# A change to a kernel

A Trainium2 kernel in Tile. Each change is traced through the code before it is run; then its result is given, and at the end why.

## The kernel

This version passes the check below. Parts that the changes do not touch are left out, as marked.

~~~python
from contextlib import ExitStack
import concourse.bass as bass
import concourse.tile as tile
from concourse import mybir
from concourse.masks import make_identity, make_upper_triangular
from concourse._compat import with_exitstack
FP = mybir.dt.float32
I32 = mybir.dt.int32
BF = mybir.dt.bfloat16
AF = mybir.ActivationFunctionType
ALU = mybir.AluOpType
AX = mybir.AxisListType
@with_exitstack
def kernel_body(
    ctx: ExitStack,
    tc: tile.TileContext,
    x: bass.AP,
    w_qkva: bass.AP,
    gamma: bass.AP,
    router_w: bass.AP,
    w0: bass.AP,
    w1: bass.AP,
    wo: bass.AP,
    out: bass.AP,
):
    nc = tc.nc
    P = 128
    B, N, D = x.shape
    NE, _, H = w0.shape
    KC = D // P
    G, S = B, N
    CAP = (int(2.0 * S / NE) + 3) // 4 * 4
    NH = CAP // P
    U = 512
    UT = U // P
    UPG = S // U
    TPG = S // P
    NC_H = -(-H // P)
    HS = [min(P, H - c * P) for c in range(NC_H)]
    HF = H // P
    EPS = 1e-5
    GB = 2
    NB = G // GB
    T = GB * TPG
    UB = GB * UPG
    NS = -(-NC_H // 2)
    FRONT = UB + 2
    SQ = 32
    SW = [min(2 * P, H - s * 2 * P) for s in range(NS)]
    const = ctx.enter_context(tc.tile_pool(name="const", bufs=1))
    wpool = ctx.enter_context(tc.tile_pool(name="weights", bufs=5))
    pa = ctx.enter_context(tc.tile_pool(name="tokens", bufs=1))
    pg = ctx.enter_context(tc.tile_pool(name="gate", bufs=1))
    route = ctx.enter_context(tc.tile_pool(name="route", bufs=2))
    pb = ctx.enter_context(tc.tile_pool(name="experts", bufs=2))
    dram = ctx.enter_context(tc.tile_pool(name="dram", bufs=1, space=bass.MemoryType.DRAM))
    psum = ctx.enter_context(tc.tile_pool(name="psum", bufs=1, space=bass.MemoryType.PSUM))
    def bank(tag, name):
        return psum.tile([P, 512], FP, tag=tag, name=name, bufs=1)
    side = ["aside"]
    def ps_a(name):
        if len(side) > 1:
            side.append(side.pop(0))
        return bank(side[-1], name)
    picked = [None]
    def ps(name):
        return bank(picked[0], name) if picked[0] else ps_a(name)
    gam = const.tile([P, KC], FP, tag="gam", name="gam")
    nc.scalar.dma_start(gam, gamma.rearrange("(c p) -> p c", p=P))
    CT = 32
    wr = const.tile([P, KC, CT], FP, tag="wr", name="wr")
    nc.gpsimd.memset(wr, 0.0)
    nc.scalar.dma_start(wr[:, :, :NE], router_w.rearrange("(c p) e -> p c e", p=P))
    wq_sb = [pb.tile([P, 3, D], FP, tag="xc", name=f"wq_{i}", bufs=2) for i in range(2)]
    def load_x(u):
        b, hf = divmod(u, UPG)
        t = pa.tile([P, UT, D], FP, tag="xt", name=f"xt{u}", bufs=4)
        nc.sync.dma_start(t, x[b, hf * U : (hf + 1) * U, :].rearrange("(i p) d -> p i d", p=P))
        return t
    def load_w(b, e, s):
        lo, w = s * 2 * P, SW[s]
        a = wpool.tile([P, 2, KC, 2 * P], FP, tag="w01", name=f"w01_{b}_{e}_{s}", bufs=5)
        nc.sync.dma_start(a[:, 0, :, :w], w0[e, :, lo : lo + w].rearrange("(k p) h -> p k h", p=P))
        nc.sync.dma_start(a[:, 1, :, :w], w1[e, :, lo : lo + w].rearrange("(k p) h -> p k h", p=P))
        return a
    def load_wo(b, e, s):
        lo, w = s * 2 * P, SW[s]
        o = wpool.tile([P, 2, D], FP, tag="wo", name=f"wo_{b}_{e}_{s}")
        if w == 2 * P:
            nc.sync.dma_start(o, wo[e, lo : lo + w, :].rearrange("(c p) d -> p c d", p=P))
        else:
            nc.sync.dma_start(o[:w, 0, :], wo[e, lo : lo + w, :])
        return o
# ... lines 94 to 101 left out
    ident = const.tile([P, P], FP, tag="ident", name="ident")
    make_identity(nc, ident)
    before = const.tile([P, P], FP, tag="before", name="before")
    make_upper_triangular(nc, before, val=1.0, diag=False)
    nc.gpsimd.tensor_scalar(before, before, -1.0, None, ALU.add)
    ones = const.tile([P, P], FP, tag="ones", name="ones")
    nc.gpsimd.memset(ones, 1.0)
    slots = const.tile([P, CAP], BF, tag="slots", name="slots")
    nc.gpsimd.iota(slots, pattern=[[1, CAP]], base=0, channel_multiplier=0,
                   allow_small_or_imprecise_dtypes=True)
    desc = const.tile([P, NE], FP, tag="desc", name="desc")
    nc.gpsimd.iota(desc, pattern=[[-1, NE]], base=NE, channel_multiplier=0,
                   allow_small_or_imprecise_dtypes=True)
    rows = const.tile([P, 2, TPG], FP, tag="rows", name="rows")
# ... lines 116 to 119 left out
    on = const.tile([P, 2 * GB * NE * TPG], FP, tag="on", name="on")
    nc.gpsimd.memset(on, 1.0)
    nc.gpsimd.memset(on.rearrange("p (n j) -> p n j", j=TPG)[:, :, 0], 0.0)
    digits = const.tile([P, NE], FP, tag="digits", name="digits")
# ... lines 124 to 133 left out
    power = const.tile([P, 2, UT], FP, tag="power", name="power")
    nc.gpsimd.memset(power, -0.5)
    class Step:
        def __init__(self, key, parts, needs=(), weight=0, banks=0, lag=0.2, rank=0, then=()):
            self.key, self.parts, self.lag, self.rank = key, list(parts), lag, rank
            self.needs = [needs, *then]
            self.weight, self.banks, self.at, self.end = weight, banks, 0, 0.0
            self.far = None, 0
        def __call__(self):
            while self.at < len(self.parts):
                self.at += 1
                self.parts[self.at - 1][2]()
        @property
        def done(self):
            return self.at == len(self.parts)
    wT = const.tile([P, KC, 3 * D], FP, tag="wT", name="wT")
    def weight_step(k, half):
        at = {}
        def turn():
            at["pw"] = ps(f"pw_{k}_{half}")
            for c in range(3):
                nc.tensor.transpose(
                    at["pw"][:, c * P : (c + 1) * P], wq_sb[half][:, c, k * P : (k + 1) * P], ident,
                )
        def scale():
            nc.scalar.activation(
                wT[:, k, half * 3 * P : (half + 1) * 3 * P], at["pw"][:, : 3 * P],
                AF.Copy, scale=gam[:, k : k + 1],
            )
        return Step(("W", k, half), [("PE", 0.4, turn), ("ACT", 0.58, scale)], banks=1, rank=-1)
    xn_d = [dram.tile([S, D], FP, tag=f"xn{g}", name=f"xn{g}") for g in range(G)]
    y_d = [dram.tile([NE * CAP, D], FP, tag=f"y{g}", name=f"y{g}") for g in range(G)]
    x1_d = [dram.tile([U, D], FP, tag=f"x1{u}", name=f"x1{u}") for u in range(G * UPG)]
    logits, gates, yrow, tok = {}, {}, {}, {}
    def moments(t, src, nm, half):
        if half == 0:
            t["st"] = pa.tile([P, UT, 6], FP, tag="bst", name=f"bst_{nm}", bufs=3)
            t["mv"] = pa.tile([P, UT, 2], FP, tag="bmv", name=f"bmv_{nm}", bufs=8)
        for i in range(half * UT // 2, (half + 1) * UT // 2):
            nc.vector.bn_stats(t["st"][:, i, :], src[:, i, :])
            nc.vector.bn_aggr(t["mv"][:, i, :], t["st"][:, i, :])
    def roots(t, nm):
        k = 2 if nm[0] == "a" else 1
        r = t["r"] = pa.tile([P, k, UT], FP, tag=f"r{k}", name=f"r_{nm}", bufs=4)
        nc.gpsimd.tensor_scalar(r[:, 0, :], t["mv"][:, :, 1], EPS, None, ALU.add)
        if k == 2:
            nc.gpsimd.tensor_scalar(r[:, 1, :], t["mv"][:, :, 1], 1e-37, None, ALU.max)
        nc.gpsimd.tensor_tensor(r, r, power[:, :k, :], ALU.pow)
    def scale_rows(dst, src, mv, rs, half):
        for i in range(half * UT // 2, (half + 1) * UT // 2):
            nc.vector.tensor_scalar(
                dst[:, i, :], src[:, i, :], mv[:, i, 0:1], rs[:, i : i + 1],
                ALU.subtract, ALU.mult,
            )
    def to_channels(pt, src, k):
        for i in range(UT):
            nc.tensor.transpose(
                pt[:, i * P : (i + 1) * P], src[:, i, k * P : (k + 1) * P], ident
            )
    alone = [True]
    carry, last_choice = {}, {}
    def unit_steps(u):
# ... lines 196 to 198 left out
        def load():
            if u + 1 < G * UPG and u + 1 not in xts:
                xts[u + 1] = load_x(u + 1)
        def first_norm():
            r, mv = t["r"], t["mv"]
            sc = t["sc"] = pa.tile([P, UT], FP, tag="sc", name=f"sc_{u}", bufs=4)
            nc.vector.scalar_tensor_tensor(
                sc, r[:, 0, :], 1e12 * float(D) ** 0.5, r[:, 1, :], ALU.mult, ALU.min
            )
            t["h"] = pa.tile([P, UT, D], FP, tag="h", name=f"h_{u}")
            if alone[0]:
                t["off"] = pa.tile([P, UT], FP, tag="off", name=f"off_{u}", bufs=4)
                nc.vector.scalar_tensor_tensor(
                    t["off"], mv[:, :, 0], -1.0, sc, ALU.mult, ALU.mult
                )
        def first_rows(half):
            if "off" not in t:
                scale_rows(t["h"], xts[u], t["mv"], t["sc"], half)
                return
            for i in range(half * UT // 2, (half + 1) * UT // 2):
                nc.scalar.activation(
                    t["h"][:, i, :], xts[u][:, i, :], AF.Identity,
                    bias=t["off"][:, i : i + 1], scale=t["sc"][:, i : i + 1],
                )
        def h_channels(k):
            if "hT" not in t:
                t["hT"] = pa.tile([P, KC, U], FP, tag="hT", name=f"hT_{u}", bufs=2)
            t["ph", k] = ps(f"pt_h{u}_{k}")
            to_channels(t["ph", k], t["h"], k)
        def rows_to_memory():
            t["hd"] = dram.tile([U, D], FP, tag="h", name=f"hd_{u}", bufs=2)
            nc.sync.dma_start(t["hd"].rearrange("(i p) d -> p i d", p=P), t["h"])
        def squares_of(what):
            rows = t["hd"] if what == "h" else xn_d[b][hf * U : (hf + 1) * U, :]
            t["sq"] = pa.tile([P, KC, U // SQ, SQ], FP, tag="sqt", name=f"sq{what}_{u}", bufs=2)
            read_squares(t["sq"], rows)
        def turn_squares_of(what, k):
            if what + "T" not in t:
                t[what + "T"] = pa.tile(
                    [P, KC, U], FP, tag=what + "T", name=f"{what}T_{u}", bufs=2 if what == "h" else 1
                )
            nc.vector.transpose(t[what + "T"][:, k, :], t["sq"][:, k].rearrange("p t c -> p (t c)"))
        def project(c, nm):
            pp = t[nm, c] = ps(f"p{nm}_{u}_{c}")
            for k in range(KC):
                nc.tensor.matmul(
                    pp, lhsT=wT[:, k, c * P : (c + 1) * P], rhs=t["hT"][:, k, :],
                    start=(k == 0), stop=(k == KC - 1),
                )
        def gate_a(c):
            at = t["at", c] = pa.tile([P, U], FP, tag="at", name=f"at_{u}_{c}", bufs=2)
            nc.scalar.activation(at, t["a", 2 * KC + c], AF.Tanh, scale=0.5)
        def gate_half(c):
            nc.gpsimd.tensor_scalar(t["at", c], t["at", c], 0.5, 0.5, ALU.mult, ALU.add)
        def scan(c):
            y = t["y", c] = pa.tile([P, U], FP, tag=f"y{c}", name=f"y_{u}_{c}", bufs=1)
            first = 0.0 if hf == 0 else carry.pop((u - 1, c))
            nc.vector.tensor_tensor_scan(y, t["at", c], t["kv", KC + c], first, ALU.mult, ALU.add)
        def carry_on(c):
            if hf == 0:
                carry[u, c] = pa.tile([P, 1], FP, tag=f"carry{c}", name=f"carry_{u}_{c}", bufs=2)
                nc.gpsimd.tensor_copy(carry[u, c], t["y", c][:, U - 1 : U])
        def mix(c):
            if "oT" not in t:
                t["oT"] = pa.tile([P, KC, U], FP, tag="oT", name=f"oT_{u}")
            nc.vector.tensor_tensor(t["oT"][:, c, :], t["q", c], t["y", c], ALU.mult)
        def turn_back(j):
            po = t["po", j] = ps(f"po_{u}_{j}")
            for i in range(2):
                for c in range(KC):
                    nc.tensor.transpose(
                        po[:, i * D + c * P : i * D + (c + 1) * P],
                        t["oT"][:, c, (2 * j + i) * P : (2 * j + i + 1) * P],
                        ident,
                    )
        def to_tokens(j):
            xs = xts[u][:, 2 * j : 2 * j + 2, :].rearrange("p i d -> p (i d)")
            nc.vector.tensor_tensor(xs, t["po", j], xs, ALU.add)
        def keep_x1():
            nc.sync.dma_start(x1_d[u].rearrange("(i p) d -> p i d", p=P), xts[u])
        def second_norm(half):
            if half == 0:
                t["xn"] = pa.tile([P, UT, D], FP, tag="xn", name=f"xn_{u}", bufs=1)
            scale_rows(t["xn"], xts[u], t["mv"], t["r"][:, 0, :], half)
            if half == 1:
                xts.pop(u)
        def keep_xn():
            nc.sync.dma_start(
                xn_d[b][hf * U : (hf + 1) * U, :].rearrange("(i p) d -> p i d", p=P), t["xn"]
            )
        def x_channels(k):
            if "xnT" not in t:
                t["xnT"] = pa.tile([P, KC, U], FP, tag="xnT", name=f"xnT_{u}", bufs=1)
            t["px", k] = ps(f"pt_x{u}_{k}")
            to_channels(t["px", k], t["xn"], k)
        def router():
            if ub == 0:
                logits[blk] = route.tile([P, T, NE], FP, tag="logits", name=f"logits{blk}", bufs=1)
            pl = t["pl"] = ps(f"pl_{u}")
            for k in range(KC):
                for i in range(UT):
                    nc.tensor.matmul(
                        pl[i * CT : (i + 1) * CT, :P], lhsT=wr[:, k, :],
                        rhs=t["xnT"][:, k, i * P : (i + 1) * P], start=(k == 0),
                        stop=(k == KC - 1), tile_position=(0, i * CT), skip_group_check=True,
                    )
        def keep_scores():
            t["scores"] = t["xnT"][:, 0, :P]
            nc.scalar.copy(t["scores"], t["pl"][:, :P])
        def turn_scores():
            t["pl"] = ps(f"pt_l{u}")
            nc.tensor.transpose(t["pl"][:, :P], t["scores"], ident)
        def keep_logits():
            nc.scalar.copy(
                logits[blk][:, ub * UT : (ub + 1) * UT, :],
                t["pl"][:, :P].rearrange("p (i c) -> p i c", c=CT)[:, :, :NE],
            )
        rank = u if u < UB else 5 + u
        def step(key, parts, needs, weight, banks=0, then=()):
            parts = [(p[0], p[1], lambda p=p: p[2](*p[3:])) for p in parts]
            early = 1.5 if key[0] in ("moments", "rows", "hT") else 0.0
            return Step((*key, u), parts, needs, weight, banks, rank=rank - early, then=then)
        w, two = u - 1, range(2)
# ... lines 322 to 338 left out
        for c in two:
            mixer += [
                step(("a", c), [("PE", 1.73, project, 2 * KC + c, "a"), ("ACT", 0.6, gate_a, c),
                                ("POOL", 0.62, gate_half, c)],
                     [("hT", 0, u), ("hT", 1, u), ("W", 0, 1), ("W", 1, 1)], 6, 1, [[("scan", c, w)] + [("a", 0, u)][:c]]),
                step(("scan", c), [("PE", 1.73, project, KC + c, "kv"), ("DVE", 1.25, scan, c),
                                   ("POOL", 0.15, carry_on, c)],
                     [("hT", 0, u), ("hT", 1, u), ("W", 0, 0), ("W", 1, 0)], 13, 1,
# ... lines 347 to 374 left out
        after_mixer.insert(
            -2, step(("scores",), [("PE", 0.7, router), ("ACT", 0.3, keep_scores)],
                 [("xnT", 0, u), ("xnT", 1, u)] + ([("softmax", blk - 1, g) for g in two] if ub == 0 else []), 6, 1))
        if u >= FRONT:
            def far(f, key, pumps):
                f.far = (*key, u), pumps
                return f
            def squares(what, after):
                return [
                    far(step((what + " in",), [("SP", 3.0, squares_of, what)], (), 0), after, 1),
                    Step(None, []),
                ] + [far(step((what + "T", k), [("DVE", 0.6, turn_squares_of, what, k)], (), 6),
                         (what + " in",), 2) for k in two]
            i = next(i for i, f in enumerate(before_mixer) if f.key == ("hT", 0, u))
            before_mixer[i:] = [step(("h out",), [("SP", 0.4, rows_to_memory)], (), 0),
                                Step(None, [])] + squares("h", ("h out",))
            i = next(i for i, f in enumerate(after_mixer) if f.key == ("xnT", 0, u))
            after_mixer[i : i + 2] = squares("xn", ("normed", 1))
            for f in before_mixer + mixer + after_mixer:
                near = {("rows", 0): ("moments", 1), ("a", 0): ("hT", 1), ("scores",): ("xnT", 1)}
                if f.key and f.key[:-1] in near:
                    far(f, near[f.key[:-1]], 1)
        return before_mixer, mixer, after_mixer
    gate_tiles = {}
    def gate_steps(n, groups):
        V = nc.vector
# ... lines 401 to 405 left out
        def over_e(a):
            return a.unsqueeze(2).to_broadcast([P, nt, NE])
        def ten(tag, shape, dt=FP):
            if tag not in v:
                v[tag] = pg.tile(shape, dt, tag=tag, name=f"{tag}_{n}")
            return v[tag]
        def by_tile(tag, shape):
            a = ten(tag, shape)
            w[tag] = a[:, :, ts] if shape[1] == 2 else a[:, ts]
            return w[tag]
        def softmax():
            if n not in gates:
                gates[n] = route.tile([P, 2, T], FP, tag="gates", name=f"gates{n}", bufs=3)
                yrow[n] = route.tile([P, 2, T], I32, tag="yrow", name=f"yrow{n}", bufs=3)
                tok[n] = route.tile([P, GB, NH, NE], I32, tag="tok", name=f"tok{n}", bufs=2)
            L = logits[n][:, ts]
            raw = by_tile("raw", [P, T, NE])
            red = by_tile("red", [P, T])
            V.tensor_reduce(red, L, AX.X, ALU.max)
            tt(raw, L, over_e(red), ALU.subtract)
        def exps():
            nc.scalar.activation(w["raw"], w["raw"], AF.Exp)
        def softmax_sum():
            raw, red = w["raw"], w["red"]
            V.tensor_reduce(red, raw, AX.X, ALU.add)
            V.reciprocal(red, red)
            tt(raw, raw, over_e(red), ALU.mult)
        def top(r, half):
            raw = w["raw"]
            if r == 0 and half == 0:
                by_tile("gt", [P, 2, T])
                by_tile("ms", [P, 2, T])
# ... lines 438 to 451 left out
        def counts():
            first = ten("mt", [P, 2 * GB * NE * TPG])[:, : 2 * ng * NE * TPG]
            total = ten("mc", [P, 2 * GB * NE * TPG])[:, : 2 * ng * NE * TPG]
            by_expert = first.rearrange("p (r g e j) -> p r g j e", r=2, g=ng, e=NE)
            for g in range(ng):
                V.tensor_copy(by_expert[:, :, g], w["m"][:, :, g * TPG : (g + 1) * TPG, :])
            V.tensor_tensor_scan(total, on[:, : 2 * ng * NE * TPG], first, 0.0, ALU.mult, ALU.add)
            w["mc"] = total.rearrange("p (r g e j) -> p r g j e", r=2, g=ng, e=NE)
        k = 2 * nt * NE
        def positions():
            m, mc = w["m"], w["mc"]
            pos_ps = w["pos_ps"] = ps(f"pos_{n}_{g0}")
            for r in range(2):
                for g in range(ng):
                    cols = slice((r * ng + g) * TPG * NE, (r * ng + g + 1) * TPG * NE)
                    nc.tensor.matmul(pos_ps[:, cols], lhsT=before,
                                     rhs=m[:, r, g * TPG : (g + 1) * TPG, :].rearrange("p t e -> p (t e)"),
                                     start=True, stop=False)
                    nc.tensor.matmul(pos_ps[:, cols], lhsT=ones, rhs=mc[:, r, g], start=False, stop=True)
            nc.tensor.matmul(pos_ps[:, k : k + ng * NE], lhsT=ones, rhs=mc[:, 0, :, TPG - 1, :],
                             start=True, stop=True)
        def keep_positions():
            w["at"] = ten("at", [P, 2 * T * NE + GB * NE])[:, : k + ng * NE]
            nc.scalar.copy(w["at"], w["pos_ps"][:, : k + ng * NE])
        def full_experts():
            w["cnt"] = ten("cnt", [P, GB, NE])[:, gs]
            V.tensor_scalar(
                w["cnt"].rearrange("p g e -> p (g e)"), w["at"][:, k:], float(CAP), None, ALU.min
            )
        def places():
            m, cnt = w["m"], w["cnt"]
            pm = w["pm"] = v["mt"].rearrange("p (r t e) -> p r t e", r=2, e=NE)[:, :, :nt]
            pv = w["at"][:, :k].rearrange("p (r t e) -> p r t e", r=2, e=NE)
            tt(pm[:, 0], pv[:, 0], m[:, 0], ALU.mult)
            tt(
                pm[:, 1].rearrange("p (g j) e -> p g j e", g=ng),
                pv[:, 1].rearrange("p (g j) e -> p g j e", g=ng),
                cnt.unsqueeze(2).to_broadcast([P, ng, TPG, NE]),
                ALU.add,
            )
            tt(pm[:, 1], pm[:, 1], m[:, 1], ALU.mult)
        def kept():
            pos = by_tile("pos", [P, 2, T])
            V.tensor_reduce(pos, w["pm"], AX.X, ALU.add)
            keep = by_tile("keep", [P, 2, T])
            V.tensor_scalar(keep, pos, float(CAP), None, ALU.is_lt)
            tt(pos, pos, keep, ALU.mult)
        def output_places():
# ... lines 500 to 503 left out
            if n == NB - 1:
# ... lines 505 to 510 left out
                last_pos = route.tile([P, T], FP, tag="last_pos", name="last_pos", bufs=1)
                last_gate = route.tile([P, T], FP, tag="last_gate", name="last_gate", bufs=1)
# ... lines 513 to 517 left out
                tt(row, g7, p7, ALU.mult)
            else:
                tt(row, ms, pos, ALU.add)
        def slot_tokens():
            m, keep = w["m"], w["keep"]
            if "tn" not in v:
                nc.gpsimd.memset(ten("tn", [P, (2 * T + 1) * 2 * NE], BF), 0.0)
            tn = v["tn"][:, : 2 * T * 2 * NE].rearrange("p (r t k e) -> p r t k e", r=2, t=T, k=2)[:, :, ts]
# ... lines 526 to 538 left out
        def one_hot(gl, part):
            pos = w["pos"]
            for q in range(part * 4, part * 4 + 4):
                r, j = divmod(q, TPG)
                t = (gl - g0) * TPG + j
                at = pg.tile([P, CAP], BF, tag="oneh", name=f"oneh_{n}_{gl}_{q}", bufs=16)
                eng = nc.gpsimd if ng < GB and part == 3 else V
                eng.tensor_scalar(at, slots, pos[:, r, t : t + 1], None, ALU.is_equal)
                hot[gl, q] = at
        def tokens(gl, part):
            if part == 0:
                w["ptok"] = ps(f"ptok_{n}_{gl}")
            for q in range(part * 4, part * 4 + 4):
                r, j = divmod(q, TPG)
                first = (r * T + gl * TPG + j) * 2 * NE
                at = (q % 4) * CT
                nc.tensor.matmul(
                    w["ptok"][at : at + CT, :CAP], lhsT=v["tn"][:, first : first + CT],
                    rhs=hot.pop((gl, q)), start=(part == 0), stop=(part == 3),
                    tile_position=(0, at), skip_group_check=True,
                )
        def keep_digits():
            w["digits"] = ten("mt", [P, 2 * GB * NE * TPG])[:, :CAP]
            nc.scalar.copy(w["digits"], w["ptok"][:, :CAP])
        def table(gl):
            w["ptok"] = ps(f"ptab_{n}_{gl}")
            for hh in range(NH):
                nc.tensor.matmul(
                    w["ptok"][:, hh * NE : (hh + 1) * NE],
                    lhsT=w["digits"][:, hh * P : (hh + 1) * P], rhs=digits, start=True, stop=True,
                )
        def keep_table(gl):
            V.tensor_copy(
                tok[n][:, gl].rearrange("p h e -> p (h e)"), w["ptok"][:, : NH * NE]
            )
        made = []
        def step(key, parts, weight, banks=0, needs=(), then=(), rank=-2 + 5.5 * (g0 == 0)):
            made.append(Step((key, n, g0), parts, list(needs) or [made[-1].key], weight, banks,
                             rank=rank, then=then))
# ... lines 578 to 591 left out
        for gl in groups:
            hots = [(f"one_hot{gl}{q}", n, g0) for q in range(4)]
            for q in range(4):
                at = ("POOL", 1.4) if ng < GB and q == 3 else ("DVE", 0.84)
                step(hots[q][0], [(*at, lambda gl=gl, q=q: one_hot(gl, q))], 13, needs=[("kept", n, g0)])
            step(f"tokens{gl}",
# ... lines 598 to 605 left out
    def combine_steps(n):
        xs, rows_of, spare = {}, {}, []
        def spare_rows():
            r = []
            for pool, tag, k in ((pb, "xc", 2), (pa, "h", 1), (pa, "oT", 1), (pb, "sq", 1),
                                 (pa, "sqt", 2)):
                for i in range(k):
                    t = pool.tile([P, UT, D], FP, tag=tag, name=f"far_{tag}_{i}", bufs=k)
                    r += [t[:, q, :] for q in range(UT)]
            return r + [
                pb.tile([P, D], FP, tag="yg", name=f"far_yg_{i}", bufs=4) for i in range(4)
            ]
        def fetch(u, i):
            b, hf = divmod(u, UPG)
            if i == 0:
                if n == NB - 1:
                    xs[u] = pa.tile([P, UT, D], FP, tag="xt", name=f"xc{u}", bufs=4)
                    late_rows[u] = xs[u]
                    if u == n * UB:
                        spare.extend(spare_rows())
                else:
                    xs[u] = pb.tile([P, UT, D], FP, tag="xc", name=f"xc{u}", bufs=2)
# ... lines 628 to 631 left out
            for r in range(2):
                if n == NB - 1:
                    yg = spare.pop(0)
                else:
                    yg = pb.tile([P, D], FP, tag="yg", name=f"yg_{u}_{i}_{r}", bufs=4)
# ... lines 637 to 641 left out
        def add(u, i, vector=True):
            b, hf = divmod(u, UPG)
            t = (u - n * UB) * UT + i
            for r, yg in enumerate(rows_of.pop((u, i))):
                gate, row = gates[n][:, r, t : t + 1], xs[u][:, i, :]
                if vector:
                    nc.vector.scalar_tensor_tensor(row, yg, gate, row, ALU.mult, ALU.add)
                else:
                    nc.gpsimd.tensor_scalar(yg, yg, gate, None, ALU.mult)
                    nc.gpsimd.tensor_tensor(row, row, yg, ALU.add)
            if i == UT - 1 and n < NB - 1:
                nc.sync.dma_start(
                    out[b, hf * U : (hf + 1) * U, :].rearrange("(i p) d -> p i d", p=P),
# ... lines 655 to 659 left out
    def last_expert_steps():
        lo = (NB - 1) * UB
        def by_token(u, j):
            at = pa.tile([P, 2, CAP], FP, tag="at", name=f"sent_{u}_{j}", bufs=2)
            for i in range(2):
                t = (u - lo) * UT + 2 * j + i
                nc.vector.tensor_scalar(
                    at[:, i, :], slots, last_choice["pos"][:, t : t + 1], last_choice["gate"][:, t : t + 1],
                    ALU.is_equal, ALU.mult,
                )
            places_of[u, j] = at
        def by_slot(u, j):
            if j == 0:
                places_of[u] = pa.tile(
# ... lines 674 to 689 left out
    def add_last_expert(u, ot):
        b, hf = divmod(u, UPG)
        for j in range(2):
            pc = bank(("z0", "z1", "pb", "aside")[(2 * u + j) % 4], f"pc_{u}_{j}")
            for i in range(2):
                for hh in range(NH):
# ... lines 696 to 700 left out
            xs = late_rows[u][:, 2 * j : 2 * j + 2, :].rearrange("p i d -> p (i d)")
            nc.vector.tensor_tensor(xs, pc, xs, ALU.add)
            r0 = hf * U + j * 2 * P
            nc.sync.dma_start(
                out[b, r0 : r0 + 2 * P, :].rearrange("(i p) d -> p i d", p=P),
                late_rows[u][:, 2 * j : 2 * j + 2, :],
            )
    units = [(n, e) for n in range(NB) for e in range(NE)]
    sets = [(n, e, s) for n, e in units for s in range(NS)]
    w01, wos, sums, inputs, cols, tbs, rows_d, squares = {}, {}, {}, {}, {}, {}, {}, {}
    def gather_unit(n, e, groups=range(GB)):
        if (n, e) not in inputs:
            inputs[n, e] = pb.tile([P, UT, D], FP, tag="xg", name=f"xg_{n}_{e}", bufs=1)
        for gl, hh in [(gl, hh) for gl in groups for hh in range(NH)]:
            nc.gpsimd.indirect_dma_start(
                out=inputs[n, e][:, gl * NH + hh, :], out_offset=None, in_=xn_d[n * GB + gl][:, :],
                in_offset=bass.IndirectOffsetOnAxis(ap=tok[n][:, gl, hh, e : e + 1], axis=0),
            )
    def input_step(n, e, k):
        at = {}
        def turn():
            if (n, e) not in cols:
                cols[n, e] = pb.tile([P, KC, GB, CAP], FP, tag="xT", name=f"xT_{n}_{e}")
            at["pt"] = ps(f"px_{n}_{e}_{k}")
            for q in range(UT):
                nc.tensor.transpose(
                    at["pt"][:, q * P : (q + 1) * P], inputs[n, e][:, q, k * P : (k + 1) * P], ident
                )
        def keep():
            nc.scalar.copy(cols[n, e][:, k, :, :].rearrange("p g s -> p (g s)"), at["pt"])
        return Step(("px", k), [("PE", 0.44, turn), ("ACT", 0.59, keep)],
                    [("gather", g) for g in range(GB)], banks=1, rank=-2)
    def by_turner(n, e):
        return e > 0 and (n, e) != units[1]
    def rows_out(n, e):
        rows_d[n, e] = dram.tile([GB * CAP, D], FP, tag="rows", name=f"rows_{n}_{e}", bufs=2)
        nc.sync.dma_start(
            rows_d[n, e].rearrange("(q p) d -> p q d", p=P), inputs.pop((n, e))
        )
    def read_squares(dst, rows):
        by = rows.rearrange("(t p) (k a c) -> a p k t c", p=SQ, k=KC, c=SQ)
        for a in range(P // SQ):
            nc.sync.dma_start(dst[a * SQ : (a + 1) * SQ], by[a])
    def squares_in(n, e):
        squares[n, e] = pb.tile([P, KC, GB * CAP // SQ, SQ], FP, tag="sq", name=f"sq_{n}_{e}", bufs=1)
        read_squares(squares[n, e], rows_d.pop((n, e)))
    def turn_squares(n, e, k):
        if (n, e) not in cols:
            cols[n, e] = pb.tile([P, KC, GB, CAP], FP, tag="xT", name=f"xT_{n}_{e}")
        nc.vector.transpose(
            cols[n, e][:, k].rearrange("p g s -> p (g s)"),
            squares[n, e][:, k].rearrange("p t c -> p (t c)"),
        )
    def column_sums(n, e, half):
        xT = cols[n, e]
        b11, b12, b21, b22 = xT[:, 0, 0], xT[:, 0, 1], xT[:, 1, 0], xT[:, 1, 1]
        if half == 0:
            tbs[n, e] = pb.tile([P, 4, CAP], FP, tag="tb", name=f"tb_{n}_{e}")
        tb = tbs[n, e]
        t1, t3, t2, t4 = (tb[:, i, :] for i in range(4))
        V = nc.vector
        if half == 0:
            V.tensor_tensor(tb[:, :2, :], xT[:, :, 1], xT[:, 0], ALU.subtract)
            return
        V.tensor_tensor(t2, b22, t1, ALU.subtract)
        V.tensor_tensor(t4, b21, t2, ALU.subtract)
        cols[n, e] = b11, b21, b22, t1, t2, t3, t4
    def row_sums(j):
        n, e, s = sets[j]
        w = SW[s]
        (a11, a12), (a21, a22) = [[w01[j][:, r, k, :w] for k in range(KC)] for r in range(2)]
        sb = pb.tile([P, 4, 2 * P], FP, tag="sb", name=f"sb_{n}_{e}_{s}")
        s1, s2, s3, s4 = (sb[:, i, :w] for i in range(4))
        eng = nc.vector if j >= len(sets) - NS + 2 else nc.gpsimd
        eng.tensor_tensor(s1, a21, a22, ALU.add)
        eng.tensor_tensor(s2, s1, a11, ALU.subtract)
        eng.tensor_tensor(s3, a11, a21, ALU.subtract)
        eng.tensor_tensor(s4, a12, s2, ALU.subtract)
        sums[j] = a11, a12, a22, s1, s2, s3, s4
    osums = {}
    def plain(n, e):
        return n == NB - 1 and e >= NE - 2
    def out_sums(j):
        n, e, s = sets[j]
        if s == NS - 1 or plain(n, e):
            return
        a11, a12, a21, a22 = [
            wos[j][:, k, i * P : (i + 1) * P] for i in range(2) for k in range(2)
        ]
        so = pb.tile([P, 4, P], FP, tag="so", name=f"so_{n}_{e}_{s}", bufs=2)
        s1, s2, s3, s4 = (so[:, i, :] for i in range(4))
        eng = nc.gpsimd
        eng.tensor_tensor(s1, a21, a22, ALU.add)
        eng.tensor_tensor(s2, s1, a11, ALU.subtract)
        eng.tensor_tensor(s3, a11, a21, ALU.subtract)
        eng.tensor_tensor(s4, a12, s2, ALU.subtract)
        osums[j] = a11, a12, a22, s1, s2, s3, s4
    class Set:
        def __init__(self, j):
            self.j = j
            self.n, self.e, self.s = sets[j]
            self.nq = min(2, NC_H - 2 * self.s)
            self.hs = HS[2 * self.s]
            self.wide = slice(0, self.nq * CAP)
            self.a = sums.pop(j)
            self.b = cols[self.n, self.e]
        def mm(self, ps, a, b, first):
            hs = self.hs
            for i in range(self.nq):
                nc.tensor.matmul(
                    ps[:hs, i * CAP : (i + 1) * CAP], lhsT=a[:, i * hs : (i + 1) * hs], rhs=b,
                    start=first and i == 0, stop=True, skip_group_check=True,
                )
        def ten(self, tag, nm, bufs):
            t = pb.tile([P, 2 * CAP], FP, tag=tag, name=f"{nm}_{self.n}_{self.e}_{self.s}", bufs=bufs)
            return t[: self.hs, self.wide]
        def cut(self, ps):
            return ps[: self.hs, self.wide]
    ys = {}
    def keep_output(n, e, gl, ps):
        ot = pb.tile([P, NH, D], FP, tag="ot", name=f"ot_{n}_{e}_{gl}")
        nc.scalar.copy(ot.rearrange("p h d -> p (h d)"), ps)
        if (n, e) == units[-1]:
            ys[gl] = ot
            return
        store_output(n, e, gl, ot)
    def store_output(n, e, gl, ot):
        nc.sync.dma_start(
            y_d[n * GB + gl][e * CAP : (e + 1) * CAP, :].rearrange("(h p) d -> p h d", p=P), ot
        )
    def outputs(st, part):
        gl, hh = divmod(part, 2)
        n, e, s, hs = st.n, st.e, st.s, st.hs
        if part % 2 == 0 and s == 0:
            ys[n, e, gl] = bank(f"y{gl}", f"py_{n}_{e}_{gl}")
        po = ys[n, e, gl]
        for i in range(st.nq):
            nc.tensor.matmul(
                po[:, hh * D : (hh + 1) * D],
                lhsT=st.hid[:hs, gl, i, hh * P : (hh + 1) * P], rhs=wos[st.j][:hs, i, :],
                start=(s == 0 and hh == 0 and i == 0), stop=True, skip_group_check=True,
            )
        if part % 2 == 1 and s == NS - 1:
            keep_output(n, e, gl, ys.pop((n, e, gl)))
    ACC = {"p1": (0, 0), "p6": (0, 1), "p2": (1, 0), "p3": (1, 1), "p7": (2, 0), "p5": (2, 1),
           "p4": (3, 0), "x": (3, 1)}
    def add_product(st, name, lhsT, rhs):
        n, e = st.n, st.e
        i, half = ACC[name]
        fresh = (n, e, i) not in ys
        if fresh:
            ys[n, e, i] = bank(f"y{i}", f"acc_{n}_{e}_{i}")
        nc.tensor.matmul(
            ys[n, e, i][:, half * CAP : (half + 1) * CAP], lhsT=lhsT, rhs=rhs,
            start=fresh, stop=True, skip_group_check=True,
        )
    def hid_sums(st, half):
        b11, b12, b21, b22 = [st.hid[:, g, k, :] for k in range(2) for g in range(2)]
        V = nc.vector
        if half == 0:
            st.tw = pb.tile([P, 4, CAP], FP, tag="tw", name=f"tw_{st.n}_{st.e}_{st.s}", bufs=2)
            V.tensor_tensor(st.tw[:, :2, :], st.hid[:, 1], st.hid[:, :, 0], ALU.subtract)
            return
        t1, t3, t2, t4 = (st.tw[:, i, :] for i in range(4))
        V.tensor_tensor(t2, b22, t1, ALU.subtract)
        V.tensor_tensor(t4, b21, t2, ALU.subtract)
        st.t = t1, t2, t3, t4
    def out_work(st):
        if plain(st.n, st.e):
            return [lambda q=q: outputs(st, q) for q in range(4)]
        if st.s == NS - 1:
            def one(name, g, i):
                hs = st.hs
                add_product(st, name, wos[st.j][:hs, 0, i * P : (i + 1) * P], st.hid[:hs, g, 0, :])
# ... lines 875 to 884 left out
    def join_outputs(n, e, part):
        V = nc.vector
        acc = {k: ys[n, e, i] for k, (i, half) in ACC.items()}
        halves = [acc[k].rearrange("p (h s) -> p h s", h=2) for k in ("p1", "p2", "p7", "p4")]
        if part == 0:
            u = yts["u"] = pb.tile([P, 3, CAP], FP, tag="u", name=f"u_{n}_{e}", bufs=1)
# ... lines 891 to 894 left out
        if part == 1:
            yt = yts[n, e] = pb.tile([P, 2, GB, CAP], FP, tag="yT", name=f"yT_{n}_{e}", bufs=1)
            V.tensor_tensor(yt[:, :, 0, :], yts["u"][:, 0::2, :], halves[1], ALU.add)
            return
        u, yt = yts.pop("u"), yts[n, e]
        V.tensor_tensor(
            yt[:, :, 1, :], u[:, 1:3, :],
            halves[2][:, 1:2, :].to_broadcast([P, 2, CAP]), ALU.add,
        )
        V.tensor_tensor(yt[:, :, 1, :], yt[:, :, 1, :], halves[3], ALU.add)
        for i in range(4):
            ys.pop((n, e, i))
    def turn_outputs(n, e, gl):
        yq = pb.tile([P, 2, CAP // SQ, SQ], FP, tag="ot", name=f"yq_{n}_{e}_{gl}")
        nc.vector.transpose(
            yq, yts[n, e][:, :, gl, :].rearrange("p i (t s) -> p i t s", s=SQ)
        )
        rows = y_d[n * GB + gl][e * CAP : (e + 1) * CAP, :].rearrange(
            "(t p) (i a c) -> a p i t c", p=SQ, i=2, c=SQ
        )
        for a in range(P // SQ):
            nc.sync.dma_start(rows[a], yq[a * SQ : (a + 1) * SQ])
        if gl == GB - 1:
            yts.pop((n, e))
    def first_sum(st):
        st.c12 = st.ten("cg", "c12", 3)
        nc.vector.tensor_tensor(st.c12, st.snap1, st.cut(st.pb), ALU.add)
    def first_gate(st):
        nc.scalar.activation(st.c12, st.c12, AF.Gelu_apprx_tanh)
    def second_gate(st):
        h22 = st.h2[: st.hs, 1, st.wide]
        nc.vector.tensor_tensor(h22, h22, st.c12, ALU.mult)
    def run_set(j, last, due, pump, between):
        V, A = nc.vector, nc.scalar
        st = Set(j)
        a11, a12, a22, s1, s2, s3, s4 = st.a
        b11, b21, b22, t1, t2, t3, t4 = st.b
        nm = f"{st.n}_{st.e}_{st.s}"
        z, p_b = bank(f"z{j % 2}", f"z_{nm}"), bank("pb", f"pb_{nm}")
        st.pb = p_b
        st.hid = pb.tile([P, GB, 2, CAP], FP, tag="hid", name=f"hid_{nm}", bufs=3)
        st.h2 = st.hid.rearrange("p g c s -> p g (c s)")
        zz = st.cut(z)
        work = [f for o in due for f in out_work(o)]
        summed = last and last.s < NS - 1 and not plain(last.n, last.e)
        joined = units[units.index((st.n, st.e)) - 1] if st.s == 1 and j > NS else None
        if joined and plain(*joined):
            joined = None
        if st.s == 1:
            shares = [1, 1, 0, 2, 0]
        elif len(due) > 1:
            shares = [1, 1, 2, 2, 2]
        elif due and plain(due[0].n, due[0].e):
            shares = [1, 0, 1, 1, 1]
        else:
            shares = [0, 2, 1, 3, 1] if st.s == 2 else [2, 0, 1, 3, 1]
        def products():
            for _ in range(min(len(work), shares.pop(0))):
                work.pop(0)()
        st.mm(z, a11, b11, True)
        snap0 = st.ten("snap", "sn0", 4)
        A.copy(snap0, zz)
        if last:
            first_gate(last)
        products()
        spare = f"z{1 - j % 2}"
        p_a = bank(spare, f"pa_{nm}")
        st.mm(p_a, a12, b21, True)
        c11 = st.ten("cg", "c11", 3)
        V.tensor_tensor(c11, snap0, st.cut(p_a), ALU.add)
        if last:
            second_gate(last)
        products()
        st.mm(z, s2, t2, False)
        st.snap1 = st.ten("snap", "sn1", 4)
        A.copy(st.snap1, zz)
        if joined:
            join_outputs(*joined, 0)
        products()
        st.mm(p_b, s1, t1, True)
        st.mm(z, s3, t3, False)
        snap2 = st.ten("snap", "sn2", 4)
        paces[0] = A.copy(snap2, zz)
        A.activation(c11, c11, AF.Gelu_apprx_tanh)
        V.tensor_tensor(st.h2[: st.hs, 1, st.wide], snap2, st.cut(p_b), ALU.add)
        if joined:
            join_outputs(*joined, 1)
        elif summed:
            hid_sums(last, 0)
        products()
        side[:] = [spare, "aside"]
        pump()
        side[:] = ["aside", spare]
        between()
        side[:] = ["aside"]
        st.mm(z, a22, t4, False)
        V.tensor_tensor(st.h2[: st.hs, 0, st.wide], zz, c11, ALU.mult)
        if joined:
            join_outputs(*joined, 2)
        products()
        st.mm(p_b, s4, b22, False)
        first_sum(st)
        if joined:
            hid_sums(last, 0)
        if summed:
            hid_sums(last, 1)
        pump()
        return st
    def blend(*lists):
        order = [((i + 0.5) / len(a), k, f) for k, a in enumerate(lists) for i, f in enumerate(a)]
        return [f for _, _, f in sorted(order, key=lambda x: x[:2])]
    def front():
        made = [weight_step(k, half) for half in (1, 0) for k in range(KC)]
        for u in range(FRONT):
            made += [f for part in units_of[u] for f in part if f.parts]
        for g in range(GB):
            made += [f for f in gate_steps(0, [g]) if f.parts]
            made.append(Step(("gather", g), [("POOL", 2.5, lambda g=g: gather_unit(0, 0, [g]))],
                             [(f"table{g}", 0, g)] + [("normed", 1, UPG * g + i) for i in range(UPG)]
                             + [("gather", 0)][:g], lag=3.0, rank=-2 + 5.5 * (g == 0)))
        made += [input_step(0, 0, k) for k in range(KC)]
        made += [Step(("columns", half), [("DVE", 0.76, lambda half=half: column_sums(0, 0, half))],
                      [("px", 0), ("px", 1), ("columns", 0)][: 2 + half], rank=-2) for half in range(2)]
        made.append(Step(("row sums",), [("POOL", 3.0, lambda: row_sums(0))], [("hT", 0, UB - 1)], rank=4.5))
        made = [f for f in made if f.key != ("load", 0)]
        by_key = {f.key: f for f in made}
# ... lines 1021 to 1024 left out
        def ready(f):
            on = f.parts[f.at][0]
            t = f.end + 0.2 if f.at else 5.0 if f.key[0] in ("W", "moments") else 0.0
            for k in f.needs[f.at] if f.at < len(f.needs) else ():
                if k in by_key:
                    if not by_key[k].done:
                        return None
                    o = by_key[k]
                    t = max(t, o.end + (o.lag if o.lag > 0.2 or o.parts[-1][0] != on else 0.0))
            if f.banks and not f.at:
                if not bank_free:
                    return None
                t = max(t, min(bank_free.values()))
            return t
        while not all(f.done for f in goal):
            now = []
            for i, f in enumerate(made):
                if not f.done:
                    t = ready(f)
                    if t is not None:
                        now.append((max(t, engine[f.parts[f.at][0]]), f.rank, i, f))
            first = min(now, key=lambda c: c[:3])
            on, us, _ = first[3].parts[first[3].at]
            wait = first[0] + max(0.2, 0.4 * us)
            at, _, _, f = min(
                (c for c in now if c[3].parts[c[3].at][0] == on and c[0] <= wait), key=lambda c: c[1:3]
            )
            _, us, run = f.parts[f.at]
            if f.banks and f.at == 0:
                held[f.key] = min(bank_free, key=bank_free.get)
                del bank_free[held[f.key]]
# ... lines 1056 to 1058 left out
            f.end = engine[on] = at + us
            if f.done and f.banks:
                bank_free[held[f.key]] = f.end + 0.2
        for f in made:
# ... lines 1063 to 1066 left out
    def blend(*lists):
        order = [((i + 0.5) / len(a), k, f) for k, a in enumerate(lists) for i, f in enumerate(a)]
        return [f for _, _, f in sorted(order, key=lambda x: x[:2])]
    def token_steps():
        lists, steps, gate = [], [], []
        for u in range(UB, G * UPG + 1):
            now = [units_of[u][1]] if u < G * UPG else []
            if u > UB:
                now.append(units_of[u - 1][2])
            else:
                steps += units_of[u][0]
            if u + 1 < G * UPG:
# ... lines 1079 to 1082 left out
            if gate:
                lists.append(steps)
                steps, gate = [], []
            if u > UB and u % UB == 0:
                gate = gate_steps(u // UB - 1, list(range(GB)))
        lists.append(steps + gate)
        return [[f for f in a if f.parts == [] or not f.done] for a in lists]
    AHEAD = 4
    def load_set(j):
        if j < len(sets):
            w01[j] = load_w(*sets[j])
    def load_out(j):
        if 0 <= j < len(sets):
            wos[j] = load_wo(*sets[j])
# ... lines 1097 to 1104 left out
    def due_in(st):
        if plain(st.n, st.e):
            return max(st.j + 1, len(sets) - 2 * NS + 2)
        return st.j + 2
    PUMPS = 2 * NE * NS
    with tc.manual_schedule():
        last, pending, late = None, [], [[] for _ in range(UB)]
        for n in range(NB):
            plan = {}
            load = [12 * (k % (2 * NS) in (2, 3)) + 7 * (k % (2 * NS) in (4, 5, 7, 8, 9, 10))
                    for k in range(PUMPS)]
            def at_pump(k, f, w=0):
                plan.setdefault(k, []).append(f)
                load[k] += w
            if n > 0:
                for i, (fetch, add) in enumerate(combine_steps(n - 1)):
                    at_pump(13 + i * 14 // 3, fetch)
                    at_pump(15 + i * 14 // 3, add, 11)
            if n + 1 < NB:
# ... lines 1124 to 1126 left out
                for k in range(PUMPS - 8):
                    done += load[k]
                    free = 1
                    while steps and done + steps[0].weight / 2 <= share * (k + 1):
                        key, pumps = steps[0].far
                        if k < placed.get(key, -pumps) + pumps:
# ... lines 1133 to 1137 left out
                        placed[steps[0].key] = k
                        at_pump(k, steps.pop(0))
                for f in steps:
                    at_pump(PUMPS - 8, f)
                at_pump(PUMPS - 7, lambda n=n: gather_unit(n + 1, 0))
            if n == NB - 1:
                for i, f in enumerate(last_expert_steps()):
                    at_pump(8 + 2 * i, f)
                for i, (fetch, add) in enumerate(combine_steps(n)):
                    k = PUMPS - 2 * NS + 2 + i * 10 // 16
                    at_pump(k, lambda fetch=fetch: paced(fetch))
                    if k + 5 < PUMPS - 2:
                        at_pump(k + 5, add)
                    else:
                        late[i // UT].append(add)
            def paced(f):
                with tc.issue_after(paces[0].ins):
                    f()
            at = [0]
            def pump():
                for f in plan.pop(at[0], []):
                    f()
                j, half = at[0] // 2 + n * NE * NS, at[0] % 2
                e, s = at[0] // (2 * NS), j % NS
                nxt = (n, e + 1) if e + 1 < NE else (n + 1, 0)
                later = (n, e + 2) if e + 2 < NE else (n + 1, 1)
                if half == 0:
                    if j == 0:
                        gather_unit(0, 1)
                    if s == NS - 1 and e + 2 != NE and later in units:
                        gather_unit(*later)
                if nxt in units:
                    if by_turner(*nxt):
                        for k, f in enumerate((rows_out, squares_in)):
                            if (s, half) == (k, 1):
                                f(*nxt)
                        if (s, half) in ((3, 1), (4, 0)):
                            turn_squares(*nxt, 1 - half)
                    if s == (4, 5)[1 - half]:
                        column_sums(*nxt, 1 - half)
                before = (n, e - 1) if e > 0 else (n - 1, NE - 1)
                if s == 2 and before in yts:
                    turn_outputs(*before, half)
                at[0] += 1
            def between():
                q = at[0] // 2
                e, s = q // NS, q % NS
                nxt = (n, e + 1) if e + 1 < NE else (n + 1, 0)
                slots = (3, 4)
                if nxt in units and not by_turner(*nxt):
                    for k in range(KC):
                        if s == slots[k]:
                            input_step(*nxt, k)()
            for j in range(n * NE * NS, (n + 1) * NE * NS):
                if j + 1 < len(sets):
                    row_sums(j + 1)
                if j > 0:
                    out_sums(j - 1)
                due = [o for o in pending if due_in(o) <= j]
                pending = pending[len(due):]
                last = run_set(j, last, due, pump, between)
                pending.append(last)
                load_set(j + AHEAD)
                load_out(j + AHEAD - 1)
        first_gate(last)
        second_gate(last)
        for o in pending:
            for part in range(4):
                outputs(o, part)
        for i, u in enumerate(range((NB - 1) * UB, NB * UB)):
            for q, f in enumerate(late[i]):
                f(vector=q % 2 == 0)
            add_last_expert(u, ys[u // UPG - (NB - 1) * GB])
_INS = ['L0_attn_x', 'L0_attn_w_qkva', 'L0_attn_gamma', 'L0_ffn_router_w',
        'L0_ffn_w0_kernel', 'L0_ffn_w1_kernel', 'L0_ffn_wo_kernel']
_OUTS = [((8, 1024, 256), 'float32')]
def kernel(**inputs):
    import numpy as _np
    import concourse.bacc as _bacc
    import concourse.tile as _tile
    from concourse import mybir as _mybir
    from concourse.bass_utils import run_bass_kernel_spmd as _run
    nc = _bacc.Bacc("TRN2", target_bir_lowering=False, num_devices=1)
    arrays, args = {}, []
    for name in _INS:
        a = _np.ascontiguousarray(inputs[name])
        arrays[f"in_{name}_dram"] = a
        args.append(nc.dram_tensor(f"in_{name}_dram", a.shape, _mybir.dt.from_np(a.dtype), kind="ExternalInput").ap())
    for i, (shape, dtype) in enumerate(_OUTS):
        dt = _mybir.dt.from_np(_np.dtype(dtype))
        args.append(nc.dram_tensor(f"out_{i}_dram", shape, dt, kind="ExternalOutput").ap())
    with _tile.TileContext(nc) as tc:
        kernel_body(tc, *args)
# ... lines 1231 to 1234 left out
~~~

## The check

Each version is built for the chip and then run in the instruction-level simulator with its race detector on. The run must end, and the outputs must be finite and agree with the reference within bounds. A version can fail by a data race, a semaphore race, a deadlock, NaN or inf, wrong values, a read of memory that it has not written, or a refusal by the build. The simulator fills memory that was never written with NaN and refuses most reads of bytes that still belong to an earlier tile. Tile gives a tile its slot at its first write; tiles of one tag take their slots in the order in which the code first writes them, while other ready work may be reordered; a deadlock over slots is found when the kernel is built.

## Change 1, to the kernel above

~~~diff
--- before.py
+++ after.py
@@ -730,8 +730,6 @@
             nc.scalar.copy(cols[n, e][:, k, :, :].rearrange("p g s -> p (g s)"), at["pt"])
         return Step(("px", k), [("PE", 0.44, turn), ("ACT", 0.59, keep)],
                     [("gather", g) for g in range(GB)], banks=1, rank=-2)
-    def by_turner(n, e):
-        return e > 0 and (n, e) != units[1]
     def rows_out(n, e):
         rows_d[n, e] = dram.tile([GB * CAP, D], FP, tag="rows", name=f"rows_{n}_{e}", bufs=2)
         nc.sync.dma_start(
@@ -924,7 +922,7 @@
     def second_gate(st):
         h22 = st.h2[: st.hs, 1, st.wide]
         nc.vector.tensor_tensor(h22, h22, st.c12, ALU.mult)
-    def run_set(j, last, due, pump, between):
+    def run_set(j, last, due, pump):
         V, A = nc.vector, nc.scalar
         st = Set(j)
         a11, a12, a22, s1, s2, s3, s4 = st.a
@@ -984,8 +982,6 @@
         products()
         side[:] = [spare, "aside"]
         pump()
-        side[:] = ["aside", spare]
-        between()
         side[:] = ["aside"]
         st.mm(z, a22, t4, False)
         V.tensor_tensor(st.h2[: st.hs, 0, st.wide], zz, c11, ALU.mult)
@@ -1167,27 +1163,23 @@
                     if s == NS - 1 and e + 2 != NE and later in units:
                         gather_unit(*later)
                 if nxt in units:
-                    if by_turner(*nxt):
-                        for k, f in enumerate((rows_out, squares_in)):
-                            if (s, half) == (k, 1):
-                                f(*nxt)
-                        if (s, half) in ((3, 1), (4, 0)):
-                            turn_squares(*nxt, 1 - half)
-                    if s == (4, 5)[1 - half]:
-                        column_sums(*nxt, 1 - half)
+                    first = nxt[1] == 0
+                    later = (nxt == units[1])
+                    at_half = 2 * s + half
+                    if at_half == (7 if first else 1 + 2 * later):
+                        rows_out(*nxt)
+                    if at_half == (8 if first else 3 + 2 * later):
+                        squares_in(*nxt)
+                    for k in range(KC):
+                        if at_half == (10 if first else 7 + k):
+                            turn_squares(*nxt, k)
+                    for k in range(KC):
+                        if at_half == 9 + k + first:
+                            column_sums(*nxt, k)
                 before = (n, e - 1) if e > 0 else (n - 1, NE - 1)
                 if s == 2 and before in yts:
                     turn_outputs(*before, half)
                 at[0] += 1
-            def between():
-                q = at[0] // 2
-                e, s = q // NS, q % NS
-                nxt = (n, e + 1) if e + 1 < NE else (n + 1, 0)
-                slots = (3, 4)
-                if nxt in units and not by_turner(*nxt):
-                    for k in range(KC):
-                        if s == slots[k]:
-                            input_step(*nxt, k)()
             for j in range(n * NE * NS, (n + 1) * NE * NS):
                 if j + 1 < len(sets):
                     row_sums(j + 1)
@@ -1195,7 +1187,7 @@
                     out_sums(j - 1)
                 due = [o for o in pending if due_in(o) <= j]
                 pending = pending[len(due):]
-                last = run_set(j, last, due, pump, between)
+                last = run_set(j, last, due, pump)
                 pending.append(last)
                 load_set(j + AHEAD)
                 load_out(j + AHEAD - 1)
~~~

### Trace

1. The diff, hunk by hunk.
- Hunk 1 removes `by_turner`; no buffer is touched by this alone.
- Hunks 2 and 3 drop `between` and the line `side[:] = ["aside", spare]` from `run_set`. This touches the order of the PSUM tags given by `ps_a`.
- Hunk 4 sends every next unit through `rows_out`, `squares_in`, `turn_squares` and `column_sums`. Tags touched: "xg" (bufs=1), DRAM "rows" (bufs=2), "sq" (bufs=1), "xT" and "tb" (pool default 2).
- Hunk 4 also removes the in-loop `input_step`, which used PE transposes, one PSUM bank and an ACT copy into "xT". It reuses the name `later`.
- Hunk 5 changes the call of `run_set`.

2. Constants. B=8, S=1024, D=256 give KC=2, GB=2, NB=4, UT=4. The xg tile is [P, 4, D], indexed `gl * NH + hh`, so NH=2, CAP=256 and NE=8. H is not printed. The old line `s == (4, 5)[1 - half]` needs s=5, and `load` uses `k % (2 * NS)` up to 10, so NS=6 fits. PUMPS is then 96, and `at_half = 2 * s + half` runs 0..11 within a unit. Pump number k equals 12e + at_half.

3. The three schedules, run by hand.
- Ordinary unit: `rows_out` 1, `squares_in` 3, `turn_squares` k=0 at 7 and k=1 at 8, `column_sums` at 9 and 10. The old code gave (0,1)=1, (1,1)=3, (3,1)=7 with k=0, (4,0)=8 with k=1, (4,1)=9 with half 0, (5,0)=10 with half 1. The numbers agree exactly.
- nxt=(0,1), `later` True: 3, 5, 7, 8, 9, 10.
- nxt=(n+1,0), `first` True: 7, 8, both turns at 10, `column_sums` at 10 and 11.
The last unit (3,7) has nxt=(4,0), which is not in `units`, so nothing is emitted. Each sequence is ascending and ends by 11.

4. Name `later`: does the boolean reach `gather_unit(*later)`? The tuple is assigned at the top of every `pump` call and used under `if half == 0`, before the reassignment. It is local to the call, so the gather always sees the tuple.

5. Who fills `inputs[nxt]` before `inputs.pop((n, e))`?
- (0,1): `gather_unit(0, 1)` at j=0, half 0, pump 0; popped at pump 3.
- (n+1,0): `at_pump(PUMPS - 7, ...)` is pump 89 = 84+5, so e=7, at_half 5; popped at 7.
- (n+1,1): gathered at e=7, s=5, half 0 (at_half 10), since `e + 2 != NE` holds for 9. It is popped at at_half 1 of unit (n+1,0).
- e=6: the gather is skipped by `e + 2 != NE`.
All four xg quarters are written by the loop over gl and hh. `gather_unit` indexes `tok[n+1]`; its placement rests in part on the left-out lines 1124 to 1126 and 1133 to 1137, and the diff does not move it.

6. The single "xg" slot: can a gather wait on a reader emitted after it? Take n=0.
- (0,0) is read by the `input_step` of `front`, before pump 0.
- (0,1) is read by `rows_out` at pump 3; (0,2) is gathered at pump 10.
- (0,7) is gathered at pump 70 and read at 73.
- (1,0) is gathered at 89 and read at 91; (1,1) is gathered at 94.
Every release precedes the next first write. (1,0) and (0,1) now have a DMA as only reader; the slot frees on that DMA's completion, which Tile tracks like any accessor. Removing `input_step` removes the pop-free read of `inputs`, and `rows_out` takes its place.

7. DRAM "rows" and the one "sq" slot. `rows_out` writes [512, 256] in full, and `read_squares` reads it with four DMAs of 32 partitions. The Trainium skill, DMA: Bandwidth & Descriptors, states that one queue does not order two DMAs, and that the second must be issued after the first's semaphore. Adjacent pumps 7 and 8 therefore rest on the tile dependency on `rows_d[n, e]`, which is a pool tile, so the wait is generated. For "sq": (0,7) is filled at pump 75 and read at 79 and 80. (1,0) is filled at 92 and read at 94. (1,1) is filled at pump 3 of the next block. No fill precedes the last read of the earlier tile.

8. `spare_rows` takes a `(pb, "sq", 1)` tile in block 3. Its first `fetch` is at `PUMPS - 2 * NS + 2` = 86, in unit (3,7), where step 3 shows no squares. The last user, (3,7)'s own squares, is read at pumps 79 and 80. The gather lines of `fetch` are left out. The printed order holds no clash.

9. Order inside pump 94 (at_half 10, `first`). The code emits the gather of (n+1,1), then `turn_squares` k=0 and k=1, then `column_sums(*nxt, 0)`. That call reads `xT[:, :, 1]` and `xT[:, 0]`, so both k are needed, and both are written by the loop above it. Pump 95 emits half 1, reading `t1` and writing t2 and t4, then sets `cols[n, e]` to the 7-tuple. Pump 95 is the final `pump()` of set s=5; `Set(j)` of the next block reads `cols` after that return, and unpacks seven names.

10. Slots of "xT" and "tb", two each. The xT of (n+1,0) is first written at pump 94 and needs the slot of (n,6), whose last matmul was in set e=6, s=5. The tile of (n,7) holds the other slot. For (0,1), at pump 7, only (0,0) is live. "tb" follows the same count, so two slots suffice.

11. Is the data the same as by the PE route? Partition a·32+p of `sq` holds row t·32+p, channels k·128+a·32+c. The Trainium skill, VectorE: DVE Perf Modes, states that this transpose turns 32×32 blocks only. After it, partition a·32+c, column t·32+p holds that element: channel on the partition, row q·128+p' on the column. `input_step` wrote the same layout, [128, 512] per k. Both operands are fp32 SBUF with dimensions 128 and 512, multiples of 32. The values are copied, so numerics are unchanged.

12. Queue cycles. On the sync queue `rows_out` at 91 waits for the gather at 89, which waits on `tok` and `xn_d`, emitted earlier. The turns at 94 wait for the DMAs of 92, which wait for the DVE turns of 79 and 80. Every wait points backwards in emission order; the cost is a stall.

13. PSUM. The removed `ps(f"px_...")` call took one bank; `side` is reset to `["aside"]` straight after the first `pump()`, so the rotation seen by later steps is as before. With fewer writers of "aside" and the spare z bank, Tile orders the remaining tiles of each tag. No tag is added, so SBUF and PSUM totals do not grow.

14. Weighing. No fault was found: the ordinary schedule is identical, and the two new schedules keep write before read and release before reuse. The riskiest new access is `column_sums(*nxt, 0)` at at_half 10 for a first expert, closed by `if at_half == (10 if first else 7 + k)` emitting both turns just before it. Residual risk lies in NS being inferred and in left-out plan lines. The version should pass.

Verdict before the run: it passes the check (chance of passing: 90 in 100).

### Result

The version passed the check. It also gave the right result on a Trainium2 chip.

## Why change 1 passed

A near version read memory that it had not written, or went out of bounds:

~~~text
RuntimeError: Attempt to read data for sbuf tensor xT_1_0_4910 (id: 895) accessed memory that's potentially conflicting with
  - xT_0_6_3833 (line 747, id: 686)
~~~

From that version to this one:

~~~diff
--- before.py
+++ after.py
@@ -1174,4 +1174,5 @@
                         if at_half == (10 if first else 7 + k):
                             turn_squares(*nxt, k)
+                    for k in range(KC):
                         if at_half == 9 + k + first:
                             column_sums(*nxt, k)
~~~

The tight spot is `at_half` 10 when `first` is true, that is for nxt = (1,0), (2,0) and (3,0). Both `turn_squares` calls and `column_sums(*nxt, 0)` fall in that one pump, since `9 + k + first` is 10 for k=0. Half 0 reads `xT[:, :, 1]`, which spans both k, so both turns must be emitted first. The second `for k in range(KC):` gives the order turn 0, turn 1, sums.

The near version had one loop, giving turn 0, sums of half 0, turn 1. The subtraction then read `xT[:, 1, 1]` before its write. "xT" has two slots, so `xT_1_0` takes the slot of `xT_0_6`, the pair in the message. The message names tiles only; in the printed code the one read of this tile emitted before turn 1 is `V.tensor_tensor(tb[:, :2, :], xT[:, :, 1], xT[:, 0], ALU.subtract)`. The other units were safe in both versions: turns at 7 and 8, sums at 9 and 10.

The order comes from the code. The refusal of bytes that still belong to an earlier tile comes from the check and its message. On a chip the near version would likely form `t3` from stale values (not run). This version gave the right result on a chip.

The trace in hindsight. Step 9 decided it: half 0 needs both k, "both are written by the loop above it". Step 10 named the slot of (n,6), which the near version's message confirms with `xT_0_6`.

Step 13 is false in "fewer writers of "aside" and the spare z bank". From `["aside", spare]`, `ps_a` rotates once and returns "aside"; `between` made at most one `ps` call per set (at s=3 and s=4), so only "aside" loses a writer, with `picked[0]` unset.

Step 2 inferred NS=6 and NE=8. Steps 5, 6 and 8 rested on left-out lines of the plan, `front` and `fetch`. The pass settles those doubts for this run.

To carry over. When a rescheduling puts the per-k writers of a tile and a reader of that tile into the same pump, list the emitted order for that pump and check that every k the reader's slice spans is written before it.
